# A change to a kernel

A Trainium2 kernel in raw Bass. Each change is traced through the code before it is run; then its result is given, and at the end why.

## The inputs

From the reference program:

~~~python
kernel_name = 'mk_decoder_preln_d1_seqx_r4_1e4f9d'
~~~

The reference program's inputs, by name, type and shape:

~~~text
x: float32 [2, 512, 1024]
ctx_4096: float32 [2, 1024, 1024]
L0_attn_q_codes: int32 [1024, 4096]
L0_attn_q_scales: float32 [8, 4096]
L0_attn_k_codes: int32 [1024, 1024]
L0_attn_k_scales: float32 [8, 1024]
L0_attn_v_codes: int32 [1024, 1024]
L0_attn_v_scales: float32 [8, 1024]
L0_attn_o_codes: int32 [4096, 1024]
L0_attn_o_scales: float32 [32, 1024]
L0_xattn_x1_scale: float32 [1]
L0_xattn_x1_zp: float32 [1]
L0_xattn_x2_scale: float32 [1]
L0_xattn_x2_zp: float32 [1]
L0_ffn_weight: float32 [1024, 1024]
~~~

## The kernel

This version passes the check below. Parts that the changes do not touch are left out, as marked.

~~~python
from contextlib import ExitStack
import numpy as np
import concourse.bass as bass
from concourse import mybir
ALU = mybir.AluOpType
ACT = mybir.ActivationFunctionType
AX_X = mybir.AxisListType.X
F32 = mybir.dt.float32
F16 = mybir.dt.float16
BF16 = mybir.dt.bfloat16
I32 = mybir.dt.int32
P = 128
B, S, D = 2, 512, 1024
NH, NKV, HD, GS = 32, 8, 128, 128
RF = NH // NKV
TT = B * S // P
TB = S // P
KB = D // P
# ... lines 19 to 22 left out
CODE_ZERO = 8.0
SOFT_SCALE = float(HD) ** -0.5
MASKED = -1e30
MAX_FROM = 3e38
# ... lines 27 to 29 left out
H_UP = 2.0 ** 10
W_UP = 2.0 ** 12
K_UP = W_UP / 4
Q_UP = W_UP * SOFT_SCALE * 4
P_UP = 2.0 ** 15
O_UP = 2.0 ** 6
F_UP = 2.0 ** 14
PIECE = 512
CHUNK = 8 * PIECE
KV_STREAM = 4 * 8
SLOTS = B * RF
N_SLOTS = NKV * SLOTS
FIRST_PIECES = 2 * B
N_CUT = NH * B
# ... lines 44 to 49 stand in the diff
K_BY_ACT = 2
K_BY_DVE = KB - K_BY_ACT
K_ALONE = 2
V_ALONE = 4
V_STAGES = 8
V_HERE = V_TILES - 2
BESIDE = ([("V", i) for i in range(V_ALONE, V_HERE - 1)] + [("Q", b) for b in range(B)] + [("V", V_HERE - 1)])
# ... lines 57 to 64 left out
V_CUT_AT = {x: (8 + 2 * x, 9 + 2 * x) for x in range(4)}
# ... lines 66 to 68 left out
ABS_AT = {x: (2 * (x - ABS_FROM), 2 * (x - ABS_FROM) + 1) for x in range(ABS_FROM, ABS_FROM + KB)}
TABLE_AT = 6
CB = D // P
UNITS = CB // B
O_LAG = 3
# ... lines 74 to 76 left out
RING = 2
# ... lines 78 to 120 left out
SCORE_AT = {0: 0, 1: 128, 2: 384, 3: 768}
SCORE_COL = {3: 0, 2: 1, 0: 2, 1: 3}
PROB_W = 1280
TURN_STEP = 3
TURN_BLOCKS = 3 * TURN_STEP + TB
TURN_W = TURN_BLOCKS * P
# ... lines 127 to 129 left out
def build(nc, x_in, ctx_in, codes, scales, q_scales, q_scalars, ffn_w, rope_cos, rope_sin, ident_in, mask_in, out):
    with ExitStack() as ctx:
        def sb(name, shape, dt):
            return ctx.enter_context(nc.sbuf_tensor(name, shape, dt))
        def psum(name):
            return ctx.enter_context(nc.psum_tensor(name, [P, 2, 512], F32))
        def sem(name):
            return ctx.enter_context(nc.semaphore(name))
        x_acc = sb("x_acc", [P, TT, D], F32)
        hT = sb("hT", [P, 2, KB, TT * P], F16)
        k_sb = sb("k_sb", [P, NKV, 2, B * S], F16)
        v_sb = sb("v_sb", [P, NKV, 2, TT, HD], F16)
        w_a = sb("w_a", [P, 2, CHUNK], F16)
        w_b = sb("w_b", [P, 2, CHUNK], F16)
        work = sb("work", [P, 4, D], F32)
        prob = sb("prob", [P, PROB_W], F32)
        q_sb = sb("q_sb", [P, 2, S], F16)
        rot = sb("rot", [P, S], F32)
        swapped = sb("swapped", [P, S], F32)
        cos_t = sb("cos_t", [P, S], F32)
        sin_t = sb("sin_t", [P, S], F32)
# ... lines 151 to 157 stand in the diff
        stats = sb("stats", [P, LN_AT_ONCE, NB, 6], F32)
        mean_var = sb("mean_var", [P, LN_AT_ONCE, 2], F32)
        root = sb("root", [P, 4, LN_AT_ONCE], F32)
        neg_max = sb("neg_max", [P, 4], F32)
        row_sum = sb("row_sum", [P, 4], F32)
        row_inv = sb("row_inv", [P, 4], F32)
        scal = sb("scal", [P, 11], F32)
        ones_b = sb("ones_b", [P, P], BF16)
# ... lines 166 to 181 stand in the diff
        prob16 = w_b[:, 1, 0:2 * TURN_W].rearrange("p (l n) -> p l n", l=2)
        i1 = w_b[:, 1, 0:2 * D].bitcast(BF16).rearrange("p (r n) -> p r n", r=2)
        scale_rows, abs_in = x_acc[:, 5, 0:PIECE], [x_acc[:, 4, r * S:(r + 1) * S] for r in range(2)]
# ... lines 185 to 189 left out
        xs = words(hT[:, :, :, :], "p l k t -> p (l k t)", TT)
# ... lines 191 to 207 left out
        def k_codes(head, kb, n=P):
# ... lines 209 to 238 left out
        q_ps, pv_ps = side_ps[:, 0, :], side_ps[:, 1, :]
# ... lines 240 to 243 left out
        def q_bank(p):
            if isinstance(p, int) and p < FIRST_PIECES:
                return (q_ps, pv_ps, q_ps, out_ps[:, 1, :])[p]
            return q_ps
# ... lines 248 to 283 left out
        o_now_ready = sem("o_now_ready")
        piece_scaled = sem("piece_scaled")
        piece_hi = sem("piece_hi")
        piece_done = sem("piece_done")
# ... lines 288 to 291 left out
        root_ready = sem("root_ready")
        norm_ready = sem("norm_ready")
        h_turned = sem("h_turned")
# ... lines 295 to 300 stand in the diff
        q_summed = sem("q_summed")
        q_hi_done = sem("q_hi_done")
        q_ready = sem("q_ready")
# ... lines 304 to 313 left out
        ao_ready = sem("ao_ready")
# ... lines 315 to 370 left out
        def q_region(i):
            return w_a, i // B % RING * KB * P + i % B * PIECE
# ... lines 373 to 376 left out
        def unit_of(i, k):
            h, b = divmod(i, B)
            return h + b, (0 if b else UNITS) + k
        def score_bank(i, u):
# ... lines 381 to 386 stand in the diff
                body(g, True)
            for g in range(CTX_GROUPS + 1, NKV):
                body(g)
        def ctx_half(g, i):
            q = (g - 1) * SLOTS + i
            dst = i2_place[i // 4][:, bass.ds(g - 1, 1), (i // 2) % 2, (i % 2) * S:(i % 2 + 1) * S]
# ... lines 393 to 395 left out
        def _(sp):
            def load_piece(n, r):
                sp.dma_start(stage_c[:, r, :], codes[bass.ds(n, 1), :, :].rearrange("a p n -> (a p) n"))\
                    .then_inc(stage_landed[r], 16)
                sp.dma_start(stage_s[:, r, :],
                             scales[bass.ds(n, 1), :].broadcast_to([P, PIECE])).then_inc(stage_landed[r], 16)
# ... lines 402 to 440 left out
            load_k(7)
            for m in range(8, 2 * NKV):
                if m < 14:
# ... lines 444 to 449 stand in the diff
                    sp.wait_ge(piece_done, n - 1)
                load_piece(KV_STREAM + n, n % 2)
            sp.wait_ge(piece_done, FIRST_PIECES - 1)
            load_piece(q_index(0, 0), 0)
            def next_pieces(g, i):
                p = g * SLOTS + i
                after = (g, i + 1) if i + 1 < SLOTS else (g + 1, 0)
                if not (known(p) and FIRST_PIECES + p + 1 >= N_CUT):
# ... lines 458 to 464 stand in the diff
            def turn(p):
                for l, done in ((0, prob_hi), (1, prob_lo)):
                    for part, (qa, qz) in enumerate(TURN_PARTS):
# ... lines 468 to 534 left out
        def _(pe):
# ... lines 536 to 539 left out
            def k_group(m, kb):
# ... lines 541 to 547 left out
                if n >= K_RING:
                    of, at = divmod(n - K_RING, KB)
# ... lines 550 to 553 left out
                for l in range(2):
                    mm = pe.matmul(k_bank(n), k_codes(head, kb), hT[:, l, kb, b * S:(b + 1) * S],
                                   start=l == 0, stop=l == 1)
                mm.then_inc(k_done, 1)
            def v_group(i, kb):
# ... lines 559 to 564 left out
                mm = three_products(proj_ps[:, i % 2, :], lambda l: hT[:, l, kb, j * P:(j + 1) * P],
                                    lambda l: v_weights[c][:, l, kb * PIECE:(kb + 1) * PIECE], kb == 0, kb == KB - 1)
                if kb == KB - 1:
                    mm.then_inc(v_done, 1)
            def turn_h(t):
# ... lines 570 to 572 left out
                for u in range(2):
                    for k in range(4):
                        mm = pe.transpose(h_bank(t)[:, u, k * P:(k + 1) * P],
                                          hn[:, t % 4, (4 * u + k) * P:(4 * u + k + 1) * P], ident[:, :])
                    mm.then_inc(h_turned, 1)
            def turn_k_rows():
                pe.wait_ge(k_rows_landed, 16)
                for c in range(KB // 2):
                    mm = pe.transpose(out_ps[:, 0, c * KV_STREAM:(c + 1) * KV_STREAM], k_rows[:, c * P:(c + 1) * P],
                                      ident[0:KV_STREAM, 0:KV_STREAM])
                mm.then_inc(k_rows_turned, 1)
            def turn_scales():
                pe.wait_ge(scale_rows_landed, 16)
                pe.wait_ge(h_ready, 2 * TT)
# ... lines 587 to 596 stand in the diff
                    elif known(p) and p == 1:
                        pe.wait_ge(o_table_ready, 1)
# ... lines 599 to 608 stand in the diff
            turn_h(0)
            turn_k_rows()
            for t in range(1, TB):
                turn_h(t)
# ... lines 613 to 642 left out
            def scores(p, i, g, u):
                b, r = i % B, score_bank(i, u)
                if u == 0:
# ... lines 646 to 651 left out
                    pe.wait_ge(q_ready, p + 1)
                if not (known(p) and 3 * p + u < 2):
                    pe.wait_ge(exp_done, p * 3 + (u - 1))
                for qb, off in SCORE_UNITS[u]:
# ... lines 656 to 658 left out
                    k = [k_sb[:, bass.ds(g, 1), l, b * S:b * S + w].rearrange("p a t -> p (a t)") for l in range(2)]
                    pe.matmul(o, q[0], k[0], start=True, stop=False)
                    pe.matmul(o, q[0], k[1], start=False, stop=False)
                    mm = pe.matmul(o, q[1], k[0], start=False, stop=True)
                mm.then_inc(s_done[u], 1)
            def weigh(p, i, g):
                b = i % B
                pe.wait_ge(prob_turned, p * TURNED + TURNED)
                if known(p) and p == 0:
# ... lines 668 to 673 stand in the diff
                    mm = pe.matmul(pv_ps[:, kb * P:S],
                                   v_sb[:, bass.ds(g, 1), l, b * TB + kb, :].rearrange("p a d -> p (a d)"),
                                   probT[:, m, at:kb + (TB - 1) * TURN_STEP + 1:TURN_STEP, :],
                                   start=(kb, l, m) == (0, 0, 0), stop=(kb, l, m) == (0, 1, 0))
                mm.then_inc(pv_done, 1)
            def o_unit(p, i, k):
                h, cb = unit_of(i, k)
                o = o_banks[k % 2]
                if k == 0:
                    pe.wait_ge(o_codes_done, p - 2)
                    if cb == 0:
                        pe.wait_ge(ao_ready, p - 1)
                if known(p) and p == O_LAG and k < 2:
                    pe.wait_ge(*((v_ready, V_TILES), (q_summed, FIRST_PIECES))[k])
                else:
                    pe.wait_ge(o_added, p * UNITS + (k - O_BACK - 1))
                for b in range(B):
                    for l in range(2):
                        mm = pe.matmul(o[:, b, :], o_codes[:, h % RING, cb * P:(cb + 1) * P],
                                       ao[:, h % 2, l, b * S:(b + 1) * S], start=l == 0, stop=l == 1)
                mm.then_inc(o_done, 1)
            def slot(g, i):
                p = g * SLOTS + i
                prev = (g, i - 1) if i else (g - 1, SLOTS - 1)
                ahead = (g, i + Q_AHEAD) if i < SLOTS - Q_AHEAD else (g + 1, i + Q_AHEAD - SLOTS)
                has_prev = not (known(p) and p == 0)
                has_ahead = not (known(p) and p >= N_SLOTS - Q_AHEAD)
                has_o = not (known(p) and p < O_LAG)
# ... lines 702 to 721 left out
                if has_o and not (known(p) and p == O_LAG):
                    o_unit(p - 1, prev[1], 3)
                scores(p, i, g, 1)
                if v_at:
# ... lines 726 to 732 stand in the diff
                    q_part(*ahead, range(1, 3))
                if v_at:
                    v_blocks(v_at[3], v_at[4])
                if has_o:
                    o_unit(p, i, 1)
                if has_ahead:
                    q_part(*ahead, range(3, KB))
                if has_o:
# ... lines 741 to 743 left out
            def two_units(b, k):
                n = TWO_FROM + b * UNITS + k
                if b == 0 and k % 2 == 0:
                    pe.wait_ge(o_codes_done, N_SLOTS - 1 + k // 2)
                if k == 0:
                    pe.wait_ge(ao_ready, (NH - 1) * B + b + 1)
# ... lines 750 to 753 left out
                for x in range(2):
                    for l in range(2):
                        mm = pe.matmul(o_banks[n % 2][:, x, :],
# ... lines 757 to 759 left out
            def column_sums(b, h, ks=range(KB)):
# ... lines 761 to 766 left out
                for k in ks:
                    mm = pe.matmul(col_ps(b, h), ones_b[:, :], i2_tile(b * KB + k)[:, h * S:(h + 1) * S],
# ... lines 769 to 771 left out
            def turn_y(t):
# ... lines 773 to 777 left out
                for c in range(CB):
                    mm = pe.transpose(o_banks[t % 2][:, c // UNITS, c % UNITS * P:(c % UNITS + 1) * P],
# ... lines 780 to 816 left out
            def dense(t):
                if t == 0:
                    pe.wait_ge(wf_turned, 2 * 16 * WF_UNITS)
                for h in range(NB):
# ... lines 821 to 836 left out
                    for k in range(KB):
                        if h == 0 and k % 4 == 0:
                            pe.wait_ge(h3_split, 2 * t + 1 + k // 4)
                        mm = three_products(proj_ps[:, h, :], lambda l: h3_T[:, t % 2, l, k, :],
# ... lines 841 to 884 left out
        def _(act):
            act.dma_start(ident[:, :], ident_in).then_inc(const_landed, 16)
            act.dma_start(swapped[:, 0:P], mask_in).then_inc(const_landed, 16)
            n_root = [0]
            def next_roots(k, c0=0):
# ... lines 890 to 900 stand in the diff
                act.activation(swapped[64:128, :], src[0:64, :], ACT.Copy).then_inc(done, 1)
            def h_part(t):
                for u in range(2):
                    act.wait_ge(h_turned, 2 * t + u + 1)
                    act.activation(hT[:, 0, 4 * u:4 * u + 4, t * P:(t + 1) * P],
                                   h_bank(t)[:, u, :].rearrange("p (k t) -> p k t", k=4), ACT.Copy, scale=H_UP)\
                        .then_inc(h_hi, 1)
            def v_scales(m):
                act.wait_ge(v_landed[m % V_STAGES], 32 * (m // V_STAGES + 1))
                act.activation(v_scaled_in(m), v_scaled_in(m), ACT.Copy, scale=W_UP).then_inc(v_up, 1)
            def v_upper(m):
                act.wait_ge(v_scaled, m + 1)
                act.activation(v_piece(m, 0), v_scaled_in(m), ACT.Copy).then_inc(v_hi, 1)
# ... lines 914 to 919 left out
            def k_swap(m):
# ... lines 921 to 923 left out
                if m == K_TILES - 2:
                    act.wait_ge(q_summed, 1)
                swap(k_sum_of(m, 0), k_swapped)
            def late_swaps():
# ... lines 928 to 930 left out
                act.activation(late_swap[64:128, :], y[0:64, :], ACT.Copy).then_inc(k_swapped, 1)
            def late_upper():
                act.wait_ge(k_summed, K_TILES)
                act.activation(k_part(K_TILES - 1, 0), late_rot, ACT.Copy).then_inc(k_hi, 1)
            def k_upper(m):
# ... lines 936 to 938 left out
                act.activation(k_part(m, 0), rot[:, :], ACT.Copy).then_inc(k_hi, 1)
            def v_evict(i):
                act.wait_ge(v_done, i + 1)
                act.activation(v_part(i, 0), proj_ps[:, i % 2, :].rearrange("p (h d) -> p h d", h=RF), ACT.Copy,
                               scale=1.0 / (H_UP * W_UP)).then_inc(v_hi_done, 1)
            def q_swap(p):
                act.wait_ge(q_done, p + 1)
                if known(p) and p < Q_AHEAD:
# ... lines 947 to 953 stand in the diff
                    act.wait_ge(s_done[2], p)
                act.activation(q_sb[:, 0, :], rot[:, :], ACT.Copy).then_inc(q_hi_done, 1)
            def exps(p, i, u):
# ... lines 957 to 959 left out
                for qb, off in SCORE_UNITS[u]:
                    w, c = (qb + 1) * P, SCORE_COL[qb]
                    ins = act.activation(prob[:, SCORE_AT[qb]:SCORE_AT[qb] + w],
                                         score_ps[:, score_bank(i, u), off:off + w], ACT.Exp,
                                         bias=neg_max[:, c:c + 1], scale=-1.0, accum_out=row_sum[:, c:c + 1])
                ins.then_inc(exp_done, 1)
            def o_cut(p, i):
                h, b = divmod(i, B)
# ... lines 968 to 970 left out
                if not (known(p) and p < RING * B):
                    act.wait_ge(o_done, p * UNITS - O_BACK)
                act.activation(o_codes[:, h % RING, b * PIECE:(b + 1) * PIECE], stage_o[:, i % 2, :], ACT.Copy,
# ... lines 974 to 980 stand in the diff
                    act.wait_ge(prob_turned, p * TURNED)
                for at, to, w in prob_runs(part):
                    ins = act.activation(prob16[:, 0, to:to + w], prob[:, at:at + w], ACT.Copy)
                ins.then_inc(prob_hi[part], 1)
            def ao_part(p, i):
                h, b = divmod(i, B)
                act.wait_ge(pv_done, p + 1)
                if not (known(p) and p < 2 * B):
                    act.wait_ge(o_done, p * UNITS + (-UNITS * b - CB))
# ... lines 990 to 1013 left out
            def slot(g, i, with_ctx=False):
                p = g * SLOTS + i
                has_prev = not (known(p) and p == 0)
                has_next = not (known(p) and p >= N_SLOTS - 1)
                has_ahead = not (known(p) and p >= N_SLOTS - Q_AHEAD)
# ... lines 1019 to 1034 left out
                if with_ctx:
                    act.wait_ge(ctx_landed, q * 16 + 16)
                    act.activation(ctx_raw[:, :], ctx_raw[:, :], ACT.Identity, scale=scal[:, 5:6],
                                   bias=scal[:, 3:4]).then_inc(ctx_scaled, 1)
# ... lines 1039 to 1044 stand in the diff
                    wf_sign(wf_early(p))
                prob_split(p, 0)
                if with_ctx:
                    act.wait_ge(ctx_clipped, q + 1)
                    act.activation(ctx_raw[:, :], ctx_raw[:, :], ACT.Copy, bias=ROUND).then_inc(ctx_rounded, 1)
                if has_ahead:
                    q_swap(p + Q_AHEAD)
                if known(p) and p == N_SLOTS - 1:
# ... lines 1053 to 1061 left out
                if with_ctx:
                    act.wait_ge(ctx_rounded, q + 1)
                    act.activation(dst, ctx_raw[:, :], ACT.Copy, bias=-(ROUND + Q_MID)).then_inc(ctx_free, 1)
# ... lines 1065 to 1246 left out
        def _(pool):
            def sine(swap_done, n, done):
                pool.wait_ge(swap_done, n + 1)
                pool.tensor_tensor(swapped[:, :], swapped[:, :], sin_t[:, :], ALU.mult).then_inc(done, 1)
            def norm(qb):
                at, w, col = SCORE_AT[qb], (qb + 1) * P, SCORE_COL[qb]
                return pool.tensor_scalar(prob[:, at:at + w], prob[:, at:at + w], row_inv[:, col:col + 1], P_UP,
                                          ALU.mult, ALU.mult)
            def prob_rest(p, part):
                pool.wait_ge(prob_hi[part], p + 1)
                for at, to, w in prob_runs(part):
# ... lines 1258 to 1263 stand in the diff
            def k_convert(m):
                pool.wait_ge(k_landed[m % 2], 16 * (m // 2 + 1))
                pool.tensor_scalar(k_codes(m // 2, m % 2 * 4, PIECE), stage_c[:, m % 2, :], -CODE_ZERO, 1.0,
                                   ALU.add, ALU.mult).then_inc(k_cut, 1)
            def v_lower(m):
                pool.wait_ge(v_hi, m + 1)
                pool.tensor_tensor(v_piece(m, 1), v_scaled_in(m), v_piece(m, 0), ALU.subtract).then_inc(v_cut, 1)
            def k_join(m):
                pool.wait_ge(k_rest, (m + 1) * K_BY_DVE)
                pool.tensor_tensor(k_sum_of(m, 0), k_sum_of(m, 0), k_sum_of(m, 1), ALU.add).then_inc(k_joined, 1)
            def k_lower(m):
                pool.wait_ge(k_hi, m + 1)
                pool.tensor_tensor(k_part(m, 1), rot[:, :], k_part(m, 0), ALU.subtract).then_inc(k_ready, 1)
# ... lines 1277 to 1279 left out
            pool.tensor_copy(mask_b[:, S - P:S], swapped[:, 0:P]).then_inc(const_ready, 1)
# ... lines 1281 to 1317 left out
            def wf_add(u):
                raw, diff = wf_place(u)
                pool.wait_ge(wf_diff, u + 1)
                pool.tensor_tensor(diff, diff, raw, ALU.add).then_inc(wf_added, 1)
            wf_clip(0)
            wf_add(0)
            def body(g, with_ctx=False):
                for i in range(SLOTS):
                    p = g * SLOTS + i
# ... lines 1327 to 1332 stand in the diff
                        pool.wait_ge(q_done, p + 1)
                        q_lo(p + 1)
                    pool.wait_ge(v_done, V_HERE)
# ... lines 1336 to 1342 left out
                            .then_inc(ctx_clipped, 1)
                    norm(0)
                    pool.wait_ge(v_done, V_HERE)
# ... lines 1346 to 1352 stand in the diff
                        wf_add(wf_early(p))
            each_group(pool, body)
            def x1_add(t):
# ... lines 1356 to 1359 left out
                pool.tensor_tensor(x1_rows(t), x1_rows(t), by_block(xs[:, t, :]), ALU.add).then_inc(x1_ready, 1)
# ... lines 1361 to 1363 left out
            def late_add(k):
                pool.wait_ge(o_scaled, k - LATE_UNITS[0] + 1)
                y = x_acc[:, 2 * k:2 * k + 2, S:B * S]
                pool.tensor_tensor(y, y, late_unit(k), ALU.add).then_inc(o_joined, 1)
# ... lines 1368 to 1378 left out
        def _(dve):
            chain = [0]
            def then_own(ins):
                chain[0] += 1
                ins.then_inc(own, 1)
                dve.wait_ge(own, chain[0])
            n_root = [0]
            def row_stats(c, t, rows=x1_rows):
                for h in range(NB):
                    ins = dve.bn_stats(stats[:, c, h, :], rows(t, h))
                return ins
            def row_roots(k, last, c0=0, between=lambda: None):
                cs = slice(c0, c0 + k)
                then_own(last)
                for c in range(c0, c0 + k):
                    ins = dve.bn_aggr(mean_var[:, c, :], stats[:, c, :, :])
                then_own(ins)
                dve.tensor_scalar(root[:, 0, cs], mean_var[:, cs, 1], EPS, None, ALU.add).then_inc(var_ready, 1)
# ... lines 1397 to 1400 left out
                then_own(dve.tensor_tensor(root[:, 3, cs], root[:, 2, cs], root[:, 0, cs], ALU.mult))
                then_own(dve.tensor_tensor(root[:, 3, cs], root[:, 3, cs], root[:, 2, cs], ALU.mult))
                then_own(dve.tensor_scalar(root[:, 3, cs], root[:, 3, cs], -0.5, 1.5, ALU.mult, ALU.add))
# ... lines 1404 to 1418 stand in the diff
                                         ALU.add, ALU.mult).then_inc(v_scaled, 1)
            def k_add(m, *kbs):
                for kb in kbs:
# ... lines 1422 to 1429 left out
            def k_cos(m):
# ... lines 1431 to 1435 left out
                if m == K_TILES - 2:
                    dve.wait_ge(q_ready, 1)
                dve.tensor_tensor(rot[:, :], k_sum_of(m, 0), cos_t[:, :], ALU.mult).then_inc(k_cosed, 1)
# ... lines 1439 to 1540 left out
            dve.tensor_tensor(scal[:, 10:11], scal[:, 10:11], scal[:, 6:7], ALU.mult).then_inc(ctx_free, 1)
            dve.memset(ones_b[:, :], 1.0).then_inc(scal_ready, 1)
            def q_cos(p):
                dve.wait_ge(q_swapped, p + 1)
                dve.tensor_tensor(q_bank(p), q_bank(p), cos_t[:, :], ALU.mult).then_inc(q_cosed, 1)
            def q_sum(p):
                dve.wait_ge(q_sined, p + 1)
                dve.wait_ge(q_cosed, p + 1)
                if known(p) and p < Q_AHEAD:
# ... lines 1550 to 1564 stand in the diff
                    dve.wait_ge(mean_ready, 1)
                dve.wait_ge(wf_signed, u + 1)
                dve.scalar_tensor_tensor(diff, diff, wf_mean[:, 0, u % KB:u % KB + 1], raw, ALU.mult, ALU.subtract)\
                    .then_inc(wf_diff, 1)
            def wf_lower(u):
                dve.wait_ge(wf_hi, u + 1)
                dve.scalar_tensor_tensor(wf_halves[:, 1, :], wf_place(u)[1], F_UP, wf_halves[:, 0, :],
                                         ALU.mult, ALU.subtract).then_inc(wf_split, 1)
# ... lines 1573 to 1608 left out
            dve.tensor_tensor(wf_mean[:, 0, :], wf_mean[:, 0, :], wf_mean[:, 1, :], ALU.add).then_inc(mean_ready, 1)
            def maxima(p, i, u):
                dve.wait_ge(const_ready, 2)
                dve.wait_ge(s_done[u], p + 1)
                for qb, off in SCORE_UNITS[u]:
                    w, c = (qb + 1) * P, SCORE_COL[qb]
                    s = score_ps[:, score_bank(i, u), off:off + w]
                    ins = dve.tensor_tensor_reduce(s, s, mask_b[:, S - w:S], -1.0, MAX_FROM, ALU.add, ALU.min,
                                                   neg_max[:, c:c + 1])
                ins.then_inc(max_ready, 1)
            def o_scales(g, i, last=None):
                j = g * RF + i // B
                of = (g, i // B - 1) if i >= B else (g - 1, RF - 1)
# ... lines 1622 to 1628 stand in the diff
                h, cb = unit_of(i, k)
                dve.wait_ge(o_done, p * UNITS + (k + 1 - O_BACK))
                y = x_acc[:, cb, :]
                u = o_banks[k % 2][:, :, :].rearrange("p b s -> p (b s)")
                s = o_now[:, h % 2, cb:cb + 1]
                if known(p) and p < O_LAG + B:
                    ins = dve.tensor_scalar(y, u, s, None, ALU.mult)
                else:
                    ins = dve.scalar_tensor_tensor(y, u, s, y, ALU.mult, ALU.add)
                ins.then_inc(o_added, 1)
            def add_two(b, k):
                dve.wait_ge(o_done, TWO_FROM + b * UNITS + k + 1)
                u = o_banks[k % 2]
                for x in range(2):
                    y, cb = x_acc[:, 2 * k + x, b * S:(b + 1) * S], 2 * k + x
                    ins = dve.scalar_tensor_tensor(y, u[:, x, :], o_now[:, (NH - 1) % 2, cb:cb + 1], y, ALU.mult, ALU.add)
                ins.then_inc(o_added, 1)
            def ao_rest(p, i):
                h, b = divmod(i, B)
                dve.wait_ge(ao_hi, p + 1)
                dve.scalar_tensor_tensor(ao[:, h % 2, 1, b * S:(b + 1) * S], pv_ps, O_UP / P_UP,
                                         ao[:, h % 2, 0, b * S:(b + 1) * S], ALU.mult, ALU.subtract)\
                    .then_inc(ao_ready, 1)
            def slot(g, i):
                p = g * SLOTS + i
                has_prev = not (known(p) and p == 0)
                has_next = not (known(p) and p >= N_SLOTS - 1)
                has_ahead = not (known(p) and p >= N_SLOTS - Q_AHEAD)
                has_o = not (known(p) and p < O_LAG)
                has_piece = not (known(p) and p + FIRST_PIECES >= N_CUT)
                n = p + FIRST_PIECES
                if known(p) and p == N_SLOTS - 1:
# ... lines 1661 to 1664 left out
                    dve.wait_ge(o_now_ready, j)
# ... lines 1666 to 1678 left out
                    for k in range(UNITS):
                        o_add(N_SLOTS, 0, k)
                    dve.wait_ge(o_now_ready, j)
                    return
                if has_o and i % B:
                    j = o_scales(g, i)
                if i or known(p):
# ... lines 1686 to 1697 stand in the diff
                        dve.wait_ge(o_now_ready, j)
                    o_add(p, i, 0)
                maxima(p, i, 2)
                if known(p) and p < 3:
                    (late_join, late_sum, late_lower)[p]()
# ... lines 1703 to 1724 stand in the diff
            def body(g, with_ctx=False):
                for i in range(SLOTS):
                    slot(g, i)
            def x1_part():
# ... lines 1729 to 1731 left out
                dve.tensor_tensor(x1_rows(0), y, by_block(xs[:, 0, :]), ALU.add).then_inc(x1_first, 1)
# ... lines 1733 to 1737 left out
            def x1_quant(t):
                dve.wait_ge(x1_scaled, t + 1)
                then_own(dve.tensor_scalar(xn[t % 2], xn[t % 2], 0.0, ROUND, ALU.max, ALU.add))
                dve.tensor_scalar(xn[t % 2], xn[t % 2], ROUND + QMAX, ROUND + Q_MID,
                                  ALU.min, ALU.subtract).then_inc(x1_shifted, 1)
            def x2_part(t, between=lambda: None):
# ... lines 1744 to 1754 left out
                for h in range(NB):
                    x1 = x1_rows(t, h)
                    ins = dve.scalar_tensor_tensor(x1, by_block((rot, swapped)[h][:, :]), scal[:, 9:10], x1,
# ... lines 1758 to 1861 left out
    rows, cols = np.arange(P)[:, None], np.arange(P)[None, :]
# ... lines 1863 to 1884 left out
~~~

## The check

Each version is built for the chip and then run in the instruction-level simulator with its race detector on. The run must end, and the outputs must be finite and agree with the reference within bounds. A version can fail by a data race, a semaphore race, a deadlock, NaN or inf, wrong values, a read of memory that it has not written, or a refusal by the build. The simulator fills memory that was never written with NaN and refuses most reads of bytes that still belong to an earlier tile.

## Change 1, to the kernel above

~~~diff
--- before.py
+++ after.py
@@ -44,6 +44,8 @@
 STREAM_FIRST = KV_STREAM + FIRST_PIECES
 NEXT_FROM = SLOTS // 2
 Q_AHEAD = 2
+EXACT = P
+Q_LEAD = 3
 K_TILES = B * NKV
 V_TILES = 2 * TT
 K_RING = 4
@@ -151,7 +153,7 @@
         stage_c = sb("stage_c", [P, 2, PIECE], I32)
         stage_s = sb("stage_s", [P, 2, PIECE], F32)
         stage_o = sb("stage_o", [P, 2, PIECE], I32)
-        o_now = sb("o_now", [P, 2, CB], F32)
+        o_now = sb("o_now", [P, 2, CB + 1], F32)
         ident = sb("ident", [P, P], F32)
         ident_b = sb("ident_b", [P, P], BF16)
         mask_b = sb("mask_b", [P, S], BF16)
@@ -166,16 +168,17 @@
         ctx_raw = sb("ctx_raw", [P, S], F32)
         sums = sb("sums", [P, 8], F32)
         wf_mean = sb("wf_mean", [P, 2, KB], F32)
-        k_scale = sb("k_scale", [P, KB // 2, 2 * NKV], F32)
         def words(t, pattern, rows):
             return t.rearrange(pattern).bitcast(F32).rearrange("p (r n) -> p r n", r=rows)
         hn = work
+        k_scale = prob[:, D:D + KB * NKV].rearrange("p (c r) -> p c r", c=KB // 2)
         work16 = work[:, :, :].rearrange("p r n -> p (r n)").bitcast(F16)
         ao_w = B * 2 * B * S
         ao = work16[:, 0:ao_w].rearrange("p (j l n) -> p j l n", j=2, l=2)
         probT = work16[:, ao_w:ao_w + 2 * TURN_W].rearrange("p (l k t) -> p l k t", l=2, k=TURN_BLOCKS)
-        o_table = work16[:, ao_w + 2 * TURN_W:ao_w + 2 * TURN_W + 2 * N_SLOTS * UNITS].bitcast(F32).rearrange(
-            "p (s c) -> p s c", c=UNITS)
+        o_table = work16[:, ao_w + 2 * TURN_W:ao_w + 2 * TURN_W + 2 * NH * (CB + 1)].bitcast(F32).rearrange(
+            "p (h c) -> p h c", c=CB + 1)
+        q_scale_rows = stage_o[:, 1, 0:NH * KB].bitcast(F32)
         o_codes = w_b[:, 0, 0:CHUNK // 2].rearrange("p (h n) -> p h n", h=RING)
         wf_words = w_b[:, 0, CHUNK // 2:CHUNK].bitcast(F32)
         wf_halves = w_b[:, 0, CHUNK - 2 * WF_W:CHUNK].rearrange("p (l n) -> p l n", l=2)
@@ -295,6 +298,11 @@
         h_hi = sem("h_hi")
         h_ready = sem("h_ready")
         q_done = sem("q_done")
+        q_scale_landed = sem("q_scale_landed")
+        q_scale_ready = sem("q_scale_ready")
+        q_exact_done = sem("q_exact_done")
+        q_based = sem("q_based")
+        q_joined = sem("q_joined")
         q_swapped = sem("q_swapped")
         q_cosed = sem("q_cosed")
         q_sined = sem("q_sined")
@@ -381,6 +389,8 @@
             return (3 * i + u) % 2
         def known(n):
             return isinstance(n, int)
+        def by_parts(p):
+            return not (known(p) and p < FIRST_PIECES)
         def each_group(eng, body):
             body(0)
             with eng.Fori(1, CTX_GROUPS + 1) as g:
@@ -444,6 +454,7 @@
                     load_v(m + 2)
                 load_k(m)
             sp.dma_start(scale_rows, scales[SCALE_ROW:SCALE_ROW + P, :]).then_inc(scale_rows_landed, 16)
+            sp.dma_start(q_scale_rows, q_scales).then_inc(q_scale_landed, 16)
             sp.wait_ge(k_cut, 2 * NKV)
             for n in range(FIRST_PIECES):
                 if n >= 2:
@@ -458,7 +469,9 @@
                     sp.wait_ge(piece_done, p + FIRST_PIECES)
                     load_piece(q_index(*after), (i + 1) % 2)
                 if not (known(p) and p + 1 >= N_SLOTS):
-                    if not (known(p) and p == 0):
+                    if known(p) and p == 0:
+                        sp.wait_ge(q_scale_ready, 1)
+                    else:
                         sp.wait_ge(q_ready, p + 1)
                         sp.wait_ge(o_codes_done, p)
                     load_o(o_index(*after), (i + 1) % 2)
@@ -587,10 +600,20 @@
                 for c in range(UNITS):
                     mm = pe.transpose(pv_ps[:, c * P:(c + 1) * P], scale_rows[:, c * P:(c + 1) * P], ident[:, :])
                 mm.then_inc(scale_rows_turned, 1)
+            def q_exact(g, i):
+                h = i // B
+                p = g * SLOTS + i
+                pe.wait_ge(piece_done, g * SLOTS + (2 * h + 2))
+                pe.wait_ge(ao_ready, p - 3)
+                for l in range(2):
+                    mm = pe.matmul(pv_ps, w_a[:, 0, h % RING * KB * P:(h % RING * KB + 1) * P],
+                                   hT[:, l, 0, i % B * S:(i % B + 1) * S], start=l == 0, stop=l == 1)
+                mm.then_inc(q_exact_done, 1)
             def q_part(g, i, kbs):
                 h, b = divmod(i, B)
                 p = g * SLOTS + i
-                if kbs[0] == 0:
+                first = 1 if by_parts(p) else 0
+                if kbs[0] == first:
                     pe.wait_ge(piece_done, g * SLOTS + (2 * h + 2))
                     if known(p) and p == 0:
                         pe.wait_ge(h_ready, 2 * TT)
@@ -599,10 +622,10 @@
                     elif known(p) and p <= FIRST_PIECES:
                         pe.wait_ge(q_summed, (1, 1, 3)[p - 2])
                     else:
-                        pe.wait_ge(q_summed, p)
+                        pe.wait_ge(q_joined, p - FIRST_PIECES)
                 for kb in kbs:
                     mm = three_products(q_bank(p), lambda l: w_a[:, l, (h % RING * KB + kb) * P:(h % RING * KB + kb + 1) * P],
-                                        lambda l: hT[:, l, kb, b * S:(b + 1) * S], kb == 0, kb == KB - 1)
+                                        lambda l: hT[:, l, kb, b * S:(b + 1) * S], kb == first, kb == KB - 1)
                 if kbs[-1] == KB - 1:
                     mm.then_inc(q_done, 1)
             pe.wait_ge(const_landed, 16 * 2)
@@ -668,6 +691,8 @@
                     pe.wait_ge(v_ready, V_HERE)
                 else:
                     pe.wait_ge(ao_ready, p)
+                if not (known(p) and (p == 0 or p >= N_SLOTS - FIRST_PIECES + 1)):
+                    pe.wait_ge(q_based, p)
                 order = [(0, 0, 0), (0, 0, 1)] + [(kb, l, m) for kb in range(1, TB) for l, m in ((0, 0), (0, 1), (1, 0))]
                 for kb, l, m in order + [(0, 1, 0)]:
                     at = kb + kb * TURN_STEP
@@ -726,7 +751,10 @@
                     v_blocks(v_at[2], v_at[3])
                 if has_o:
                     o_unit(p, i, 0)
-                if has_ahead:
+                parts = by_parts(p + Q_AHEAD)
+                if has_ahead and parts:
+                    q_exact(*ahead)
+                elif has_ahead:
                     q_part(*ahead, range(0, 1))
                 scores(p, i, g, 2)
                 if has_ahead:
@@ -890,11 +918,13 @@
                 n_root[0] += 1
                 act.wait_ge(var_ready, n_root[0])
                 act.activation(root[:, 1, c0:c0 + k], root[:, 0, c0:c0 + k], ACT.Sqrt).then_inc(root_ready, 1)
-            def piece(n, r, region, up, free):
+            def piece(n, r, region, up, free, exact=0):
                 w, col = region
                 act.wait_ge(piece_scaled, n + 1)
                 act.wait_ge(*free)
-                act.activation(w[:, 0, col:col + PIECE], stage_s[:, r, :], ACT.Copy, scale=up)\
+                if exact:
+                    act.activation(w[:, 0, col:col + exact], stage_c[:, r, 0:exact], ACT.Copy, bias=-CODE_ZERO)
+                act.activation(w[:, 0, col + exact:col + PIECE], stage_s[:, r, exact:PIECE], ACT.Copy, scale=up)\
                     .then_inc(piece_hi, 1)
             def swap(src, done):
                 act.activation(swapped[0:64, :], src[64:128, :], ACT.Copy)
@@ -947,7 +977,19 @@
                     act.wait_ge(k_summed, K_TILES - 2 + p)
                 if not (known(p) and p == 0):
                     act.wait_ge(q_summed, p)
-                swap(q_bank(p), q_swapped)
+                if by_parts(p):
+                    act.wait_ge(q_joined, p - FIRST_PIECES + 1)
+                swap(rot if by_parts(p) else q_bank(p), q_swapped)
+            def q_base(g, i):
+                p = g * SLOTS + i
+                act.wait_ge(q_exact_done, p - FIRST_PIECES + 1)
+                act.wait_ge(q_ready, p)
+                if known(p) and p < Q_LEAD * B:
+                    act.wait_ge(q_scale_ready, 1)
+                else:
+                    act.wait_ge(o_now_ready, g * RF + (i // B - (Q_LEAD - 1)))
+                act.activation(rot[:, :], pv_ps, ACT.Copy, scale=o_now[:, (i // B + 1) % 2, CB:CB + 1])\
+                    .then_inc(q_based, 1)
             def q_hi(p):
                 act.wait_ge(q_summed, p + 1)
                 if not (known(p) and p == 0):
@@ -974,7 +1016,7 @@
                                bias=-CODE_ZERO).then_inc(o_codes_done, 1)
             def q_cut(p, i):
                 free = (q_done, p + (RING - i % B))
-                piece(p + FIRST_PIECES, i % 2, q_region(i), Q_UP, free)
+                piece(p + FIRST_PIECES, i % 2, q_region(i), Q_UP, free, (EXACT, 0)[i % B])
             def prob_split(p, part):
                 act.wait_ge(norm_done, p * 2 + (part + 1))
                 if part == 0 and not (known(p) and p == 0):
@@ -1039,6 +1081,8 @@
                 exps(p, i, 2)
                 if has_piece:
                     q_cut(p, i)
+                if has_ahead and by_parts(p + Q_AHEAD):
+                    q_base(*((g, i + Q_AHEAD) if i < SLOTS - Q_AHEAD else (g + 1, i + Q_AHEAD - SLOTS)))
                 if known(p) and 0 < p < O_LAG:
                     v_evict(V_HERE + p - 1)
                 if known(p) and wf_early(p) is not None:
@@ -1258,6 +1302,9 @@
                     ins = pool.tensor_tensor(prob16[:, 1, to:to + w], prob[:, at:at + w], prob16[:, 0, to:to + w],
                                              ALU.subtract)
                 ins.then_inc(prob_lo[part], 1)
+            def q_turn(p):
+                pool.wait_ge(q_swapped, p + 1)
+                pool.tensor_tensor(rot[:, :], rot[:, :], cos_t[:, :], ALU.mult).then_inc(q_cosed, 1)
             def q_lo(p):
                 pool.wait_ge(q_hi_done, p + 1)
                 pool.tensor_tensor(q_sb[:, 1, :], rot[:, :], q_sb[:, 0, :], ALU.subtract).then_inc(q_ready, 1)
@@ -1327,6 +1374,9 @@
                     if with_ctx:
                         q = (g - 1) * SLOTS + i
                         pool.wait_ge(ctx_free, q + 1)
+                    if not (known(p) and p >= N_SLOTS - 1) and by_parts(p + 1):
+                        sine(q_swapped, p + 1, q_sined)
+                        q_turn(p + 1)
                     if known(p) and wf_early(p) is not None:
                         wf_clip(wf_early(p))
                     if not (known(p) and p >= N_SLOTS - 1):
@@ -1346,7 +1396,7 @@
                     pool.wait_ge(inv_ready[1], p + 1)
                     norm(1).then_inc(norm_done, 1)
                     prob_rest(p, 0)
-                    if not (known(p) and p >= N_SLOTS - Q_AHEAD):
+                    if not by_parts(p + Q_AHEAD):
                         sine(q_swapped, p + Q_AHEAD, q_sined)
                     prob_rest(p, 1)
                     if known(p) and wf_early(p) is not None:
@@ -1404,15 +1454,15 @@
                 then_own(dve.tensor_tensor(root[:, 3, cs], root[:, 3, cs], root[:, 2, cs], ALU.mult))
             def normalise(dst, src, c):
                 return dve.tensor_scalar(dst, src, mean_var[:, c, 0:1], root[:, 3, c:c + 1], ALU.subtract, ALU.mult)
-            def piece_scale(n, r):
+            def piece_scale(n, r, exact=0):
                 dve.wait_ge(stage_landed[r], (n - r) * 16 + 32)
-                dve.scalar_tensor_tensor(stage_s[:, r, :], stage_c[:, r, :], -CODE_ZERO, stage_s[:, r, :],
-                                         ALU.add, ALU.mult).then_inc(piece_scaled, 1)
-            def piece_lo(n, r, region, up):
+                dve.scalar_tensor_tensor(stage_s[:, r, exact:PIECE], stage_c[:, r, exact:PIECE], -CODE_ZERO,
+                                         stage_s[:, r, exact:PIECE], ALU.add, ALU.mult).then_inc(piece_scaled, 1)
+            def piece_lo(n, r, region, up, exact=0):
                 w, col = region
                 dve.wait_ge(piece_hi, n + 1)
-                dve.scalar_tensor_tensor(w[:, 1, col:col + PIECE], stage_s[:, r, :], up, w[:, 0, col:col + PIECE],
-                                         ALU.mult, ALU.subtract).then_inc(piece_done, 1)
+                dve.scalar_tensor_tensor(w[:, 1, col + exact:col + PIECE], stage_s[:, r, exact:PIECE], up,
+                                         w[:, 0, col + exact:col + PIECE], ALU.mult, ALU.subtract).then_inc(piece_done, 1)
             def v_scale(m):
                 dve.wait_ge(v_up, m + 1)
                 dve.scalar_tensor_tensor(v_scaled_in(m), v_codes_in(m), -CODE_ZERO, v_scaled_in(m),
@@ -1550,15 +1600,28 @@
                     dve.wait_ge(k_ready, K_TILES - 2 + p)
                 if not (known(p) and p == 0):
                     dve.wait_ge(q_ready, p)
-                dve.tensor_tensor(rot[:, :], q_bank(p), swapped[:, :], ALU.add).then_inc(q_summed, 1)
+                dve.tensor_tensor(rot[:, :], rot[:, :] if by_parts(p) else q_bank(p), swapped[:, :], ALU.add)\
+                    .then_inc(q_summed, 1)
+            def q_join(p):
+                dve.wait_ge(q_done, p + 1)
+                dve.wait_ge(q_based, p - FIRST_PIECES + 1)
+                dve.tensor_tensor(rot[:, :], q_bank(p), rot[:, :], ALU.add).then_inc(q_joined, 1)
             def scale_table():
                 dve.wait_ge(scale_rows_turned, 1)
                 turned = pv_ps.rearrange("p (c r) -> p r c", c=UNITS)
                 for s0, row, step, n in O_ROWS:
-                    ins = dve.tensor_scalar(o_table[:, s0:s0 + n, :], turned[:, row:row + (n - 1) * step + 1:step, :],
-                                            1.0 / O_UP, None, ALU.mult)
+                    ins = dve.tensor_scalar(
+                        o_table[:, s0 // B:(s0 + n) // B, 0:CB].rearrange("p h (b c) -> p h b c", b=B),
+                        turned[:, row:row + (n - 1) * step + 1:step, :].rearrange("p (h b) c -> p h b c", b=B),
+                        1.0 / O_UP, None, ALU.mult)
                 ins.then_inc(o_table_ready, 1)
                 dve.wait_ge(o_table_ready, 1)
+                dve.wait_ge(q_scale_landed, 16)
+                rows = q_scale_rows.rearrange("p (h k) -> p h k", k=KB)
+                dve.tensor_scalar(o_table[:, 0:NH - Q_LEAD, CB], rows[:, Q_LEAD:NH, 0], Q_UP, None, ALU.mult)
+                dve.tensor_scalar(o_table[:, NH - Q_LEAD:NH, CB], rows[:, NH - Q_LEAD:NH, 0], Q_UP, None, ALU.mult)
+                dve.tensor_scalar(o_now[:, 1, CB:CB + 1], rows[:, Q_LEAD - 1:Q_LEAD, 0], Q_UP, None, ALU.mult)\
+                    .then_inc(q_scale_ready, 1)
             def wf_difference(u):
                 raw, diff = wf_place(u)
                 if u == 0:
@@ -1622,7 +1685,7 @@
                 if last is not None:
                     j, of = last, (NKV - 1, RF - 1)
                 dve.tensor_copy(o_now[:, of[1] % 2, :],
-                                o_table[:, bass.ds(of[0] * SLOTS + of[1] * B, B), :].rearrange("p s c -> p (s c)"))\
+                                o_table[:, bass.ds(of[0] * RF + of[1], 1), :].rearrange("p h c -> p (h c)"))\
                     .then_inc(o_now_ready, 1)
                 return j
             def o_add(p, i, k):
@@ -1686,12 +1749,16 @@
                     maxima(p, i, 0)
                 if known(p) and p == 0:
                     wf_difference(0)
-                if has_next:
+                if has_next and not by_parts(p + 1):
                     q_sum(p + 1)
                 if not (i or known(p)):
-                    maxima(p, i, 0)
+                    dve.wait_ge(q_ready, p + 1)
                 if has_o and not (known(p) and p == O_LAG):
                     o_add(p - 1, (i - 1) % SLOTS, 3)
+                if not (i or known(p)):
+                    maxima(p, i, 0)
+                if has_next and by_parts(p + 1):
+                    q_sum(p + 1)
                 maxima(p, i, 1)
                 if has_o:
                     if i % B:
@@ -1703,22 +1770,24 @@
                 dve.wait_ge(exp_done, p * 3 + 2)
                 dve.reciprocal(row_inv[:, 0:3], row_sum[:, 0:3]).then_inc(inv_ready[0], 1)
                 if has_piece:
-                    piece_scale(n, i % 2)
+                    piece_scale(n, i % 2, (EXACT, 0)[i % B])
                 dve.wait_ge(exp_done, p * 3 + 3)
                 dve.reciprocal(row_inv[:, 3:4], row_sum[:, 3:4]).then_inc(inv_ready[1], 1)
                 if known(p) and wf_late(p) is not None:
                     wf_lower(wf_late(p))
                 if has_piece:
-                    piece_lo(n, i % 2, q_region(i), Q_UP)
+                    piece_lo(n, i % 2, q_region(i), Q_UP, (EXACT, 0)[i % B])
                 if has_o:
                     o_add(p, i, 1)
                 if known(p) and wf_early(p) is not None:
                     wf_difference(wf_early(p))
+                if has_ahead and by_parts(p + Q_AHEAD):
+                    q_join(p + Q_AHEAD)
                 if has_o:
                     o_add(p, i, 2)
                 if known(p) and 0 < p < O_LAG:
                     v_rest(V_HERE + p - 1)
-                if has_ahead:
+                if has_ahead and not by_parts(p + Q_AHEAD):
                     q_cos(p + Q_AHEAD)
                 if has_prev:
                     ao_rest(p - 1, (i - 1) % SLOTS)
~~~

### Trace

1. Hunks in order.
 - Constants `EXACT = P`, `Q_LEAD = 3`; `o_now` grows from `[P, 2, 8]` to `[P, 2, 9]`.
 - `k_scale` loses its own SBUF tensor and becomes `prob[:, 1024:1280]`; `o_table` becomes `[32 heads, 9]`; new `q_scale_rows = stage_o[:, 1, 0:256]` as F32.
 - Five new semaphores; `by_parts(p)` is true from p = 4 on and for loop values.
 - SP: a load of `q_scales`, and a wait on `q_scale_ready` before the p = 0 `load_o`.
 - PE: `q_exact` into `pv_ps`; `q_part` starts at kb 1 by parts; `weigh` waits on `q_based`.
 - ACT: `piece` with exact columns, `q_swap` from `rot`, `q_base`.
 - Pool: `q_turn`, with sine moved to p + 1.
 - DVE: piece halves, `q_sum` on `rot`, `q_join`, `scale_table`, `o_scales`, new slot order.

2. Shapes. `prob` is 1280 wide, so `prob[:, D:D + KB * NKV]` is 1024 to 1088, 64 columns. With KB = 8, NKV = 8, c = 4, r is 16 = 2 * NKV, the old shape `[P, 4, 16]`. It fits. Score block 3 occupies 768 to 1280, so the first `exps(0, 0, u)` for that block overwrites `k_scale`. Its readers are K-phase DVE adds and ACT's `k_evict`, and the first scores need K. Late K tiles (`late_join`, `late_sum`) run in slots 0 to 2, but they join already scaled sums. `late_join` is in a left-out part; scaling happens in `k_add` and in ACT's `k_evict`, also left out. Nothing printed reads `k_scale` after slot 0.

3. `o_table`: 2 * 32 * 9 = 576 16-bit words against the former 2 * 64 * 4 = 512. `work16` is 4 * 1024 * 2 = 8192. `ao_w` is 2 * 2 * 2 * 512 = 4096. TURN_W is (9 + 4) * 128 = 1664, doubled 3328. Sum 4096 + 3328 + 576 = 8000, inside 8192. `q_scale_rows`: `stage_o` is I32 and the slice is `[P, 256]`; NH * KB = 256. It fits.

4. Does anything overwrite `stage_o[:, 1]` before `q_scale_rows` is consumed? `load_o(.., (i + 1) % 2)` at p = 0 writes row 1, and SP now waits `q_scale_ready` 1 first. That increment is on the last of three DVE `tensor_scalar` instructions; DVE runs in FIFO order and the earlier two write other cells. Readers on DVE start in order, so their reads precede the last completion. The data are reached through `dve.wait_ge(q_scale_landed, 16)`. Closed.

5. `scale_table` views: `o_table[:, s0 // B:(s0 + n) // B, 0:CB]` with (b c) split as b = 2, c = 4, and `turned[..]` as (h b). Both are `[P, n/2, 2, 4]`. `O_ROWS` is left out; whether each s0 and n is even cannot be read, although 4-aligned groups per KV head would be. The Q column: head h's row stores q scale of head h + 3 for h below 29, and rows 29 to 31 store 29 to 31. `o_now[:, 1, 8]` takes head 2's.

6. Which `o_now` half feeds `q_base` for head H? Ahead i with i // B = h uses index `(h + 1) % 2`. `o_scales` for head H' copies row H' into `o_now[H' % 2]`, carrying the scale of H' + 3; H' = H - 3 gives parity (H + 1) % 2. Matches. For H = 2, index 1: the seed. `q_base` wait: p below 6 uses `q_scale_ready`; p = 6 is H = 3, wait `o_now_ready >= 0 * 4 + (3 - 2) = 1`, the first copy, H' = 0. Good.

7. Can the next copy into the same half overrun the read? Head H reads `o_now[(H + 1) % 2]`; copy H - 1 replaces copy H - 3. `o_scales` for H' runs in slot 2(H' + 1) + 1, as `if has_o and i % B: j = o_scales(g, i)` with `of = i // B - 1` when i >= B. So copy 0 is at slot 3, copy 1 at slot 5. `q_base` for p = 2H, 2H + 1 runs in slots 2H - 2, 2H - 1; copy H - 1 is at slot 2H + 1. Copy H - 3 is at 2H - 3. By then DVE has run `q_join(2H + 1)` in slot 2H - 1, after `q_based`. Ordered. The seed: head 2 read in slots 2 and 3; copy 1 at slot 5. Closed. The extra column of o_now does not reach `o_add`, which uses cb below 8.

8. Q data flow by counts. `q_exact` for p = 4 occurs in slot 2 and writes `pv_ps` after `ao_ready >= 1`; in general `ao_ready >= p - 3`, that is slot s needs s - 1 units, meaning unit s - 2 evicted. Is unit s - 1's `pv_ps` still pending? `weigh(s - 1)` is in a left-out piece of `slot`; it writes `pv_ps` with `ao_ready >= p` and `q_based >= p`. For weigh(w), `q_based >= w` means bases up to p = w + 3 are read, that is q_exact issued in slot w + 1. So weigh(w) runs after q_exact of slot w + 1, hence in slot w + 1 after it. Order at slot s: q_exact (after unit s - 2 evicted), then q_base, then weigh(s - 1), then ao. weigh(s - 1) waits `q_based >= s - 1`; bases at slots 2..s number s - 1. Consistent. weigh(0) is exempt from `q_based`, and sits in slot 1; slot 2's q_exact waits ao_ready 1. Last: bases end with p = 63, 60 in all; weigh(60) needs 60, and is not exempt (exempt from 61). Good; weigh inside slot 61 equals the last q_exact slot. Closed.

9. `q_bank` for p = 4 on is `q_ps`, bank 0 of `side_ps`; `q_exact` uses `pv_ps`, bank 1. `q_part` first wait: `q_joined >= p - 4`, for p = 5 one join, of p = 4, so `q_ps` is read before reuse. For p = 4 the tuple's third value applies: `q_summed >= 3`, the p = 2 sum that read `q_ps`. But `q_bank(1)` is `pv_ps`: q_exact for p = 4 follows scores of unit 1, which wait `q_ready >= 2` and so the p = 1 sum, and weigh(0) in that bank, read out by `ao_ready >= 1`. Closed.

10. `rot` sequence, slot s, unit n = s + 2. `q_base` waits `q_ready >= n`: units up to n - 1 = s + 1 done, and ready(s + 1) comes from Pool's `q_lo` in slot s. Then base writes `rot`, `q_join` adds, ACT `q_swap(n)` waits `q_joined >= n - 3` and `q_summed >= n`, reads `rot`. In the next slot Pool does `sine(q_swapped, n)` and `q_turn(n)`, in place on `rot` after the swap's read. DVE `q_sum(n)` waits `q_sined` and `q_cosed` n + 1, then `q_hi`, `q_lo`. Writer chain is complete. `q_cosed` and `q_sined` change engine at p = 4: DVE's `q_cos(3)` increment is in slot 1 and Pool's `q_turn(4)` follows `q_swapped` 5, which follows the p = 3 sum. Ordered.

11. Exact codes: w_a half 0 holds codes minus 8 in columns 0 to 128 for pieces with i even; half 1 is left unwritten there, and `q_exact` reads only half 0, kb 0 of that ring entry. `q_region` col for i even starts at ring * 1024, so kb 0 is right. The scale: hT holds H_UP, other kbs have Q_UP * scale; the base scales by Q_UP * q scale. One scale per partition works since output rows are Q features; `q_scales` presumably `[P, NH * KB]`, its packing left out.

12. Ordering of the exact activation: `piece_hi` is on the second activation. It reads `stage_c[:, r]`, whose reload waits `piece_done`, later. The ring cell is free after `(q_done, p + (RING - i % B))`: for i even `q_done >= p + 2`, units to p + 1. At slot p even the piece is for head p/2 + 2, replacing head p/2, units p and p + 1. `q_exact(p + 1)` precedes its `q_part` on PE, so it is covered.

13. Cycle check, DVE slot: does `q_sum(p + 1)` come late enough? PE `scores(s, .., 1)` precedes q_exact; ACT `q_base` stands after `exps(2)` and `q_cut`, while `exps` needs DVE `maxima`. DVE `piece_lo` comes before `q_join`. `q_join` needs `q_done(n)`, whose `q_part(3..)` follows `o_unit(p, i, 1)` on PE; that waits `o_added >= 4p + 1 - O_BACK - 1`, and DVE adds units 0, 1 around `piece_lo`. `o_add(p, i, 1)` precedes the join, and `o_unit(.., 1)` needs only earlier adds. No loop. At i = 0 in the loop DVE waits `q_ready >= p + 1`, from Pool's slot p - 1 after DVE's `q_sum(p)`, issued in slot p - 1. Satisfied.

14. Pool order in slot s: sine and `q_turn(s + 1)` need `q_swapped` of slot s - 1 by ACT, which needs `q_join(s + 1)` in DVE slot s - 1. Then `q_lo(s + 1)` needs the sum by DVE, preceding `norm(0)`. ACT `q_hi` sits in the left-out part; `q_base` in slot s needs `q_ready` s + 2, after that. Closed. The `by_parts(p + Q_AHEAD)` Pool guard leaves sine for p = 2, 3 only, with 0 and 1 earlier.

15. Weighing: capacity, scales, bank turns, counts and `rot` chain hold. Riskiest new access is `q_exact` overwriting `pv_ps` between two attention products; `pe.wait_ge(ao_ready, p - 3)` and `pe.wait_ge(q_based, p)` close it. Left unseen are the `O_ROWS` splits and the late K readers of `k_scale`. The forecast is a pass.

Verdict before the run: it passes the check (chance of passing: 70 in 100).

### Result

The version passed the check. It also gave the right result on a Trainium2 chip.

## Why change 1 passed

A near version was refused by the build:

~~~text
AssertionError: ran out of SBUF while allocating tensor k_scale (dt.float32[128, 4, 16]); need 256B, have 224B (base=229120, top=229344)
  line 1949, in kernel: build(nc, *args, out)
  line 171, in build: k_scale = sb("k_scale", [P, KB // 2, 2 * NKV], F32)
  line 135, in sb: return ctx.enter_context(nc.sbuf_tensor(name, shape, dt))
~~~

From that version to this one:

~~~diff
--- before.py
+++ after.py
@@ -169,8 +169,8 @@
         sums = sb("sums", [P, 8], F32)
         wf_mean = sb("wf_mean", [P, 2, KB], F32)
-        k_scale = sb("k_scale", [P, KB // 2, 2 * NKV], F32)
         def words(t, pattern, rows):
             return t.rearrange(pattern).bitcast(F32).rearrange("p (r n) -> p r n", r=rows)
         hn = work
+        k_scale = prob[:, D:D + KB * NKV].rearrange("p (c r) -> p c r", c=KB // 2)
         work16 = work[:, :, :].rearrange("p r n -> p (r n)").bitcast(F16)
         ao_w = B * 2 * B * S
@@ -1752,4 +1752,6 @@
                 if has_next and not by_parts(p + 1):
                     q_sum(p + 1)
+                if not (i or known(p)):
+                    dve.wait_ge(q_ready, p + 1)
                 if has_o and not (known(p) and p == O_LAG):
                     o_add(p - 1, (i - 1) % SLOTS, 3)
~~~

The place that could most easily have broken is SBUF space. The change widens `o_now` from `[P, 2, CB]` to `[P, 2, CB + 1]`, 64 to 72 bytes per partition, and the memory was nearly full. The near version kept `k_scale = sb("k_scale", [P, KB // 2, 2 * NKV], F32)`, 4 * 16 * 4 = 256 bytes. The build refused it: `need 256B, have 224B`, with 229344 - 229120 = 224. The shortfall is 32 bytes; it fits 72 bytes rounded up to 96, likely in 32-byte steps. Without the growth, exactly 256 would have been free.

This version allocates nothing there: `k_scale = prob[:, D:D + KB * NKV]` reuses columns 1024 to 1087 of `prob`, 64 floats, the same `[P, 4, 16]`. The rule deciding the refusal comes from the message: a tensor must fit in the bytes left.

The alias is safe only if the K scales are dead before `exps` writes score block 3, columns 768 to 1279. The writer and readers of `k_scale` are left out. The passing run, race detector included, reported no conflict, and the chip's result was right.

The trace in hindsight. The forecast was right. Step 2 came nearest, checking the alias in `prob` against block 3, but it rested on left-out K readers. No step saw that the alias pays for the 32 bytes of `o_now`: step 15's "capacity" rests on `work16` (8000 of 8192) and on views, with no SBUF total.

False: step 1, "`prob[:, 1024:1280]`"; the slice ends at 1024 + 64 = 1088, as step 2 has it. Also false: step 10, "`q_cosed` and `q_sined` change engine at p = 4"; only `q_cosed` moves, from DVE's `q_cos` to Pool's `q_turn`, while `q_sined` comes from Pool's `sine` both before and after.

Steps 5 (`O_ROWS`), 8 and 9 (`weigh` in `slot`), 11 (packing of `q_scales`) and 14 (sine for 0 and 1) leaned on left-out lines. The result settles those doubts for this program, along with the K readers.

To carry over. When a change widens an SBUF tensor in a nearly full kernel, add up the padded bytes; when a buffer is moved into another to pay for it, check that its last read precedes the host's first write there.
